# A change to a kernel

A Trainium2 kernel in raw Bass. Each change is traced through the code before it is run; then its result is given, and at the end why.

## The inputs

From the reference program:

~~~python
kernel_name = 'mk_adaln_attn_ffn_d1_seqx_r4_40f01f'
~~~

The reference program's inputs, by name, type and shape:

~~~text
x: float32 [2, 1024, 256]
fside_16xSxS_0: float32 [16, 1024, 1024]
cond_64: float32 [2, 64]
mask_BxS_bk0: bool [2, 1024]
L0_cond_g_in: float32 [256]
L0_cond_null_attn_bias: float32 [16]
L0_cond_Wq: float32 [256, 1024]
L0_cond_Wkv: float32 [256, 128]
L0_cond_Wo: float32 [1024, 256]
L0_cond_g_out: float32 [256]
L0_attn_Wq: float32 [32, 256]
L0_attn_bq: float32 [32]
L0_attn_Wk: float32 [32, 256]
L0_attn_bk: float32 [32]
L0_attn_Wv: float32 [256, 256]
L0_attn_bv: float32 [256]
L0_attn_gamma: float32 [1]
L0_cond2_wt: float32 [8, 256]
L0_cond2_wg: float32 [8, 64]
L0_cond2_w_gate: float32 [8, 256, 128]
L0_cond2_w_up: float32 [8, 256, 128]
L0_cond2_w_down: float32 [8, 128, 256]
L0_cond2_sw_gate: float32 [256, 256]
L0_cond2_sw_up: float32 [256, 256]
L0_cond2_sw_down: float32 [256, 256]
L0_ffn_w_router: float32 [256]
L0_ffn_w_block: float32 [256, 256]
~~~

## The kernel

This version passes the check below. Parts that the changes do not touch are left out, as marked.

~~~python
from contextlib import ExitStack
import concourse.bass as bass
from concourse import mybir
F32 = mybir.dt.float32
BF16 = mybir.dt.bfloat16
U8 = mybir.dt.uint8
ALU = mybir.AluOpType
ACT = mybir.ActivationFunctionType
AX_X = mybir.AxisListType.X
P = 128
B, N, D = 2, 1024, 256
TB = N // P
NT = B * TB
KD = D // P
CH = 512
NC_ = B * N // CH
H1, DH = 16, 64
NP1 = H1 // 2
H2, DQ, DV = 8, 4, 32
# ... lines 20 to 31 left out
I32 = mybir.dt.int32
# ... lines 33 to 77 left out
def program(nc, x, bias1, cond, mask, g_in, null_bias, wq1, wkv1, wo1, g_out, wq2T, bq2, wk2T, bk2, wv2T,
            bv2, gamma, wtT, wgT, w_gate, w_up, w_down, sw_gate, sw_up, sw_down, w_router, w_block, out):
    top = ExitStack()
    with top:
# ... lines 82 to 85 left out
        def tensor(stack, name, shape, dt=F32):
            return stack.enter_context(nc.sbuf_tensor(once(name), shape, dt))
        def psum(stack, name, shape, dt=F32):
            return stack.enter_context(nc.psum_tensor(once(name), shape, dt))
        sems = [0]
        def sem(stack, name):
            sems[0] += 1
            return stack.enter_context(nc.semaphore(name))
# ... lines 94 to 160 left out
        early_keys = tensor(top, "early_keys", [1, 1], mybir.dt.int32)
# ... lines 162 to 167 left out
        def mix_all():
            with ExitStack() as s2:
                V2 = tensor(s2, "V2", [P, NT, H2 * DV])
                OB = tensor(s2, "OB", [P, NT, H2 * DV])
                parts_dram = [nc.dram_tensor(f"parts_{n}", (3, H2 * DQ, B * N), BF16).ap() for n in "qk"]
                with ExitStack() as st:
                    W2 = [tensor(st, f"W2{n}", [P, KD, H2 * DQ]) for n in "qk"]
                    b2 = [tensor(st, f"b2{n}", [H2 * DQ, 1]) for n in "qk"]
                    Wv = tensor(st, "Wv", [P, KD, D])
                    bv_b = tensor(st, "bv_b", [P, D])
                    QF = [tensor(st, f"QF{n}", [H2 * DQ, B * N]) for n in "qk"]
                    RF = tensor(st, "RF", [H2 * DQ, B * N])
                    PA = [tensor(st, f"PA{n}", [H2 * DQ, 3, B * N], BF16) for n in "qk"]
# ... lines 181 to 188 left out
                    s_parts = [sem(st, f"s_parts{n}") for n in "qk"]
# ... lines 190 to 195 left out
                    def _(sp):
# ... lines 197 to 200 left out
                        sp.dma_start(bv_b[:, :], bv2.rearrange("(a n) -> a n", a=1).broadcast_to([P, D])).then_inc(s_w, 16)
# ... lines 202 to 206 left out
                    def _(pe):
# ... lines 208 to 218 left out
                        for n in range(2):
                            for c in range(NC_):
# ... lines 221 to 223 left out
                                for k in range(KD):
                                    mm = pe.matmul(psQ[m % 2][0:H2 * DQ, :], W2[n][:, k, :], FT[:, k, c * CH:(c + 1) * CH],
# ... lines 226 to 242 left out
                    def _(dve):
                        chain, after, count = own_results(dve, s_dve)
                        dve.wait_ge(s_w, 96)
                        for n in range(2):
                            for c in range(NC_):
                                dve.wait_ge(s_q, n * NC_ + c + 1)
                                dve.tensor_scalar(QF[n][:, c * CH:(c + 1) * CH], psQ[(n * NC_ + c) % 2][0:H2 * DQ, :],
                                                  b2[n][:, 0:1], float(DQ) ** -0.5 if n == 0 else 1.0,
# ... lines 251 to 261 left out
                        for t in range(NT):
                            dve.wait_ge(s_v, t + 1)
                            dve.tensor_tensor(V2[:, t, :], psV[t % 2][:, 0:D], bv_b[:, :], ALU.add).then_inc(s_vc, 1)
                with ExitStack() as st:
# ... lines 266 to 269 left out
                    KS = DQ * 6
# ... lines 271 to 311 left out
                    def _(sp):
                        def load(i):
                            for b in range(B):
                                wait(sp, s_done, (i - 1) * NU + (b + 1) * TB)
                                row = 0
                                for n, first in PAIRS:
                                    sp.dma_start(QA[b][row:row + n * DQ, :],
                                                 parts_dram[0][0:n, bass.ds(i * DQ, DQ), b * N:(b + 1) * N]
                                                 ).then_inc(qk_loaded[b], 16)
                                    for c in range(n):
                                        sp.dma_start(KA[b][row + c * DQ:row + (c + 1) * DQ, :],
                                                     parts_dram[1][first, bass.ds(i * DQ, DQ), b * N:(b + 1) * N]
                                                     ).then_inc(qk_loaded[b], 16)
                                    row += n * DQ
# ... lines 326 to 453 left out
                with ExitStack() as st:
                    gam = tensor(st, "gam", [P, 1])
# ... lines 456 to 459 left out
                    def _(sp):
                        sp.dma_start(gam[:, :], gamma.rearrange("(a n) -> a n", a=1).broadcast_to([P, 1])).then_inc(s_g, 16)
                    @blk.vector
                    def _(dve):
                        dve.wait_ge(s_g, 16)
                        for c in range(4):
                            s = slice(4 * c, 4 * c + 4)
                            dve.scalar_tensor_tensor(out=A[:, s, :], in0=OB[:, s, :], scalar=gam[:, 0:1], in1=A[:, s, :],
# ... lines 468 to 472 left out
        def mix_few():
# ... lines 474 to 479 left out
            with ExitStack() as st:
# ... lines 481 to 565 left out
                def _(pe):
# ... lines 567 to 576 left out
                    def project(n, hh):
                        for k in range(KD):
                            mm = pe.matmul(projected(n, hh)[:, :], W2x[n][:, k, hh, :], FT2[:, k, :],
# ... lines 580 to 584 left out
                    for n in range(2):
                        for hh in range(2):
                            for k in range(KD):
                                mm = pe.matmul(psT[0][:, 2 * n + hh:2 * n + hh + 1], W2x[n][:, k, hh, :], FTn[:, k, 0:1],
# ... lines 589 to 602 left out
                    def scores(s):
# ... lines 604 to 606 left out
                        for q in range(2):
                            for x, j in enumerate(js):
                                rows = slice(32 * j, 32 * j + DQ)
# ... lines 610 to 618 left out
                    for i in range(NR):
                        for k in range(KD):
                            mm = pe.matmul(psO[i // 2][:, (i % 2) * D:(i % 2 + 1) * D], FT2[:, k, i * P:(i + 1) * P],
                                           Wv2[:, k, :], start=k == 0, stop=k == KD - 1)
                        if i % 2:
                            mm.then_inc(s_v, 1)
                    for k in range(KD):
                        mm = pe.matmul(psT[0][:, 0:D], FTn[:, k, :], Wv2[:, k, :], start=k == 0, stop=k == KD - 1)
# ... lines 627 to 634 left out
                    for s in range(NSP + 2):
# ... lines 636 to 660 left out
                        if s == 5:
                            pe.wait_ge(z_dve, 3)
                            pe.matmul(psZ[:, :], ones8[:, :], M0[:, :, :].rearrange("h b d -> h (b d)"),
# ... lines 664 to 686 left out
                def _(act):
# ... lines 688 to 691 left out
                    for hh in range(2):
                        act.wait_ge(s_k, hh + 1)
                        act.activation(KE[:, hh, :], projected(1, hh)[:, :], ACT.Identity,
                                       bias=b2x[1][:, hh:hh + 1]).then_inc(s_ke, 1)
# ... lines 696 to 778 left out
                def _(dve):
                    chain, after, count = own_results(dve, s_dve)
                    dve.wait_ge(few_w, 16 * FEW_W)
                    chain(dve.tensor_scalar(b2h[:, :], b2x[0][:, :], float(DQ) ** -0.5, None, ALU.mult))
# ... lines 783 to 785 left out
                    def queries(hh):
                        dve.wait_ge(s_q, hh + 1)
                        dve.tensor_scalar(QE[:, hh, :], projected(0, hh)[:, :], float(DQ) ** -0.5, b2h[:, hh:hh + 1],
# ... lines 789 to 791 left out
                    chain(dve.scalar_tensor_tensor(out=QN[:, :], in0=psT[0][:, 0:2], scalar=float(DQ) ** -0.5, in1=b2h[:, :],
                                                   op0=ALU.mult, op1=ALU.add))
                    chain(dve.tensor_tensor(KN[:, :], psT[0][:, 2:4], b2x[1][:, :], ALU.add), True)
                    for hh in range(2):
                        chain(dve.tensor_scalar(QNb[:, hh, :], BD[:, hh, :], QN[:, hh:hh + 1], None, ALU.mult))
                        ins = dve.tensor_scalar(KNb[:, hh, :], BD[:, hh, :], KN[:, hh:hh + 1], None, ALU.mult)
# ... lines 798 to 827 left out
                    for g in range(2):
                        dve.wait_ge(s_v, g + 1)
                        dve.tensor_tensor(V2[:, 2 * g:2 * g + 2, :], psO[g][:, :].rearrange("p (i d) -> p i d", d=D),
                                          bv_b[:, :].unsqueeze(1).broadcast_to([P, 2, D]), ALU.add).then_inc(s_ve, 1)
                    dve.wait_ge(s_vn, 1)
                    dve.tensor_tensor(Vn[:, :], psT[0][:, 0:D], bv_b[:, :], ALU.add).then_inc(s_vne, 1)
                    def weights(g):
# ... lines 835 to 842 left out
                        chain(dve.tensor_scalar(rg[:, two, hs], rg[:, two, hs], gam[:, 0:1], None, ALU.mult), True)
# ... lines 844 to 856 left out
                    for s in range(NSP + 2):
# ... lines 858 to 893 left out
                        if s == 3:
# ... lines 895 to 899 left out
                            dve.tensor_tensor(M0[:, :, :], M0[:, :, :], mask8[:, :].unsqueeze(1).broadcast_to([H2, B, D]),
                                              ALU.mult).then_inc(z_dve, 1)
                        if s == 5:
                            dve.wait_ge(z_pe, 4)
                            chain(dve.scalar_tensor_tensor(out=CB[:, 0, :], in0=psZ[:, 0:D],
                                                           scalar=gam[:, 0:1], in1=A[:, 0, :], op0=ALU.mult, op1=ALU.add))
                            dve.scalar_tensor_tensor(out=CB[:, 1, :], in0=psZ[:, D:2 * D],
                                                     scalar=gam[:, 0:1], in1=A[:, 0, :], op0=ALU.mult, op1=ALU.add
# ... lines 908 to 913 left out
        def attend_few():
# ... lines 915 to 921 left out
            with ExitStack() as st:
                Wo = tensor(st, "Wo", [P, NP1, D])
                BI = tensor(st, "BI", [P, H1, WU])
# ... lines 925 to 927 left out
                NVd = tensor(st, "NVd", [P, NP1 * H1])
                ones16 = tensor(st, "ones16", [H1, P])
                xn = tensor(st, "xn", [P, NR, D])
                KT2 = tensor(st, "KT2", [P, B, W2])
                V1 = tensor(st, "V1", [P, NR, DH])
# ... lines 933 to 938 left out
                Pn = tensor(st, "Pn", [P, NR, H1])
                PnT = tensor(st, "PnT", [H1, NR * P])
                NVW = tensor(st, "NVW", [H1, D])
# ... lines 942 to 1000 left out
                def _(sp):
# ... lines 1002 to 1010 left out
                    sp.dma_start(Wq[:, :, 3 * P:], wq[:, :, 3 * P:]).then_inc(s_wqb, 16)
                    for g in range(1, 4):
                        bias(g)
                    for n, (w, bb) in enumerate(((wq2T, bq2), (wk2T, bk2))):
                        sp.dma_start(W2c[n][:, :, :, :, :], w.rearrange("(k p) (h j c) -> p k h j c", p=P, h=2, j=4)
                                     ).then_inc(few_w, 16)
                        sp.wait_ge(few_z, 1 + n)
                        for h in range(H2):
                            j = h % 4
                            sp.dma_start(b2x[n][32 * j:32 * j + DQ, h // 4:h // 4 + 1],
                                         bb[h * DQ:(h + 1) * DQ].rearrange("(c a) -> c a", a=1)).then_inc(few_w, 16)
                    sp.dma_start(Wv2[:, :, :], wv2T.rearrange("(k p) n -> p k n", p=P)).then_inc(few_w, 16)
                    sp.dma_start(bv_b[:, :], bv2.rearrange("(a n) -> a n", a=1).broadcast_to([P, D])).then_inc(few_w, 16)
                    sp.dma_start(gam[:, :], gamma.rearrange("(a n) -> a n", a=1).broadcast_to([P, 1])).then_inc(few_w, 16)
# ... lines 1025 to 1032 left out
                def _(pool):
# ... lines 1034 to 1040 left out
                    for n in range(2):
                        pool.memset(b2x[n][:, :], 0.0).then_inc(few_z, 1)
                    for n in range(2):
                        pool.memset(W2x[n][:, :, :, :], 0.0).then_inc(few_z, 1)
                    pool.memset(BD[:, :, :], 1.0).then_inc(few_z, 1)
                    pool.memset(mask8[:, :], 1.0).then_inc(few_z, 1)
                    pool.memset(ones8[:, :], 1.0).then_inc(few_z, 1)
                    pool.wait_ge(few_z, 7)
                    pool.affine_select(out=BD[:, :, :], in_=BD[:, :, :], compare_op=ALU.is_ge, fill=0.0, base=0,
                                       pattern=[[0, 2], [0, 2], [-32, 4]], channel_multiplier=1).then_inc(few_z, 1)
                    pool.wait_ge(few_z, 8)
                    pool.affine_select(out=BD[:, :, :], in_=BD[:, :, :], compare_op=ALU.is_ge, fill=0.0, base=DQ - 1,
                                       pattern=[[0, 2], [0, 2], [32, 4]], channel_multiplier=-1).then_inc(few_z, 1)
                    pool.wait_ge(few_z, 9)
                    for hh in range(2):
                        pool.memset(BD[:, hh, 4 * (1 - hh):4 * (2 - hh)], 0.0).then_inc(few_z, 1)
                    pool.affine_select(out=mask8[:, :], in_=mask8[:, :], compare_op=ALU.is_equal, fill=0.0, base=0,
                                       pattern=[[1, H2], [0, DV]], channel_multiplier=-1).then_inc(few_z, 1)
                    for d in range(ND):
                        p, b = d // B, d % B
                        U = UU[d % 3]
                        if d == 4:
                            pool.wait_ge(few_w, 16 * FEW_W)
                            for n in range(2):
                                for k in range(KD):
                                    ins = pool.tensor_copy(
                                        W2x[n][:, k, :, :].rearrange("p h (j r) -> p h j r", r=32)[:, :, :, 0:DQ],
                                        W2c[n][:, k, :, :, :])
# ... lines 1069 to 1079 left out
                def _(pe):
# ... lines 1081 to 1089 left out
                    for k in range(KD):
                        mm = pe.matmul(psS[2][:, :], Wx[:, k, 0:P], FT[:, k, 0:CH], start=k == 0, stop=k == KD - 1)
                    mm.then_inc(s_k, 1)
                    pe.wait_ge(s_wqa, 16)
                    def queries(p, to, n):
                        for k in range(KD):
                            mm = pe.matmul(to[:, 0:n], Wq[:, k, p * P:(p + 1) * P], FT[:, k, 0:n],
# ... lines 1097 to 1104 left out
                    def scores(d):
# ... lines 1106 to 1118 left out
                        for lo, w, qt in ((0, W1, 0), (W1, W2, 1)):
                            for he in range(2):
                                rows = slice(he * DH, (he + 1) * DH)
# ... lines 1122 to 1135 left out
                    for i in range(NR):
                        for k in range(KD):
                            mm = pe.matmul(psX[0][:, i * DH:(i + 1) * DH], FT[:, k, i * P:(i + 1) * P],
                                           Wx[:, k, P:P + DH], start=k == 0, stop=k == KD - 1)
                    mm.then_inc(s_v, 1)
                    for j in range(ND + 1):
# ... lines 1142 to 1146 left out
                        if j >= 1:
# ... lines 1148 to 1155 left out
                            for he in range(2):
                                to = psX[d % 2][he * DH:(he + 1) * DH, :]
# ... lines 1158 to 1163 left out
                            if nq < ND:
                                if j == 1:
                                    pe.wait_ge(s_wqb, 16)
                                for k in range(KD):
                                    mm = pe.matmul(psX[d % 2][:, KQ:CH], Wq[:, k, (nq // B) * P:(nq // B + 1) * P],
                                                   FT[:, k, (nq % B) * KQ:(nq % B + 1) * KQ],
                                                   start=k == 0, stop=k == KD - 1)
                            elif nq == ND:
                                pe.wait_ge(s_wo, 16)
                                pe.wait_ge(s_nvw, 1)
                                for p in range(NP1):
                                    mm = pe.matmul(psX[d % 2][0:H1, KQ:CH], NVd[:, p * H1:(p + 1) * H1], Wo[:, p, :],
# ... lines 1176 to 1194 left out
                    for i in range(NR):
                        mm = pe.transpose(psT[0][0:H1, i * P:(i + 1) * P], Pn[:, i, :], ident[:, :])
# ... lines 1197 to 1206 left out
                def _(act):
# ... lines 1208 to 1215 left out
                    act.activation(KT2[:, :, 1:W2], psS[2][:, :].rearrange("p (b n) -> p b n", b=B), ACT.Copy,
                                   scale=float(DH) ** -0.5).then_inc(s_ke, 1)
                    act.wait_ge(s_q0, 1)
                    act.copy(Q0[:, 0:2, :].rearrange("p a n -> p (a n)"), psX[0][:, :]).then_inc(s_qa, 1)
                    for j in range(-1, ND + 1):
# ... lines 1221 to 1238 left out
                        if j >= 1:
# ... lines 1240 to 1246 left out
                            if d + QPRE == ND:
                                act.copy(NVW[:, :], psX[d % 2][0:H1, KQ:CH]).then_inc(nvw_done, 1)
# ... lines 1249 to 1251 left out
                    act.copy(PnT[:, :], psT[0][0:H1, :]).then_inc(pnt_done, 1)
# ... lines 1253 to 1256 left out
                def _(dve):
# ... lines 1258 to 1284 left out
                    m8 = mask_b[:, :, :].bitcast(U8)
# ... lines 1286 to 1292 left out
                    for c in (0, W1):
                        chain(dve.tensor_copy(BI[:, :, c], nb_b[:, :]))
                    dve.tensor_scalar(KT2[:, :, 0], nkv_c[:, 0:1].broadcast_to([P, B]), float(DH) ** -0.5, None, ALU.mult
                                      ).then_inc(s_kn, 1)
                    dve.wait_ge(s_nvd, 1)
                    for he in range(2):
                        rows = slice(he * DH, (he + 1) * DH)
                        ins = dve.tensor_copy(NVd[rows, he::H1 + 2], nkv_c[rows, 1:2].broadcast_to([DH, NP1]))
# ... lines 1301 to 1314 left out
                    for j in range(-2, ND + 1):
# ... lines 1316 to 1339 left out
                        if d == 0:
                            dve.wait_ge(s_v, 1)
                            dve.tensor_copy(V1[:, :, :].rearrange("p i d -> p (i d)"), psX[0][:, 0:NR * DH]).then_inc(s_ve, 1)
# ... lines 1343 to 1354 left out
        def attend_all(s1):
            KT = tensor(s1, "KT", [G + 1, B * N])
            V1 = tensor(s1, "V1", [P, NT, DH])
            NSC = tensor(s1, "NSC", [P, H1, B, TB])
            nv_b = tensor(s1, "nv_b", [P, DH])
            causal = tensor(s1, "causal", [P, P])
            with ExitStack() as st:
                Wkv = tensor(st, "Wkv", [P, KD, 2 * DH])
                Wq = tensor(st, "Wq", [P, KD, H1 * DH])
                Gn = tensor(st, "Gn", [P, KD, H1])
                prod = tensor(st, "prod", [P, KD, H1, DH])
                nk_b = tensor(st, "nk_b", [P, DH])
                nb_b = tensor(st, "nb_b", [P, H1])
                mask_w = tensor(st, "mask_w", [G + 1, B * N // 4], mybir.dt.int32)
# ... lines 1369 to 1387 left out
                psN = psum(st, "psN", [P, NT, H1])
                blk = st.enter_context(nc.Block())
                @blk.sync
                def _(sp):
# ... lines 1392 to 1396 left out
                    sp.dma_start(Wq[:, :, :], wq1.rearrange("(k p) n -> p k n", p=P)).then_inc(s_w, 16)
# ... lines 1398 to 1400 left out
                def _(act):
                    small = [(nk_b[:, :], cond[0:1, :].broadcast_to([P, G])),
                             (nv_b[:, :], cond[1:2, :].broadcast_to([P, G])),
                             (nb_b[:, :], null_bias.rearrange("(a h) -> a h", a=1).broadcast_to([P, H1])),
# ... lines 1405 to 1420 left out
                def _(pool):
# ... lines 1422 to 1427 left out
                    for k in range(KD):
                        pool.tensor_tensor(prod[:, k, :, :], Wq[:, k, :].rearrange("p (h d) -> p h d", h=H1),
                                           nk_b[:, :].unsqueeze(1).broadcast_to([P, H1, DH]), ALU.mult
                                           ).then_inc(s_prod, 1)
                @blk.vector
                def _(dve):
# ... lines 1434 to 1449 left out
                    chain(dve.tensor_scalar(nb_b[:, :], nb_b[:, :], -1.0, None, ALU.mult))
# ... lines 1451 to 1454 left out
                    for c in range(2):
                        dve.wait_ge(s_v, c + 1)
                        chain(dve.tensor_copy(V1[:, c * TB:(c + 1) * TB, :],
                                              psV[:, c, :].rearrange("p (t d) -> p t d", d=DH)))
                    dve.wait_ge(s_ns, 1)
                    for b in range(B):
                        chain(dve.scalar_tensor_tensor(
                            out=NSC[:, :, b, :].rearrange("p h t -> p t h"), in0=psN[:, b * TB:(b + 1) * TB, :],
                            scalar=-float(DH) ** -0.5, in1=nb_b[:, :].unsqueeze(1).broadcast_to([P, TB, H1]),
                            op0=ALU.mult, op1=ALU.add))
                @blk.tensor
                def _(pe):
# ... lines 1467 to 1478 left out
                    for c in range(NC_):
                        if c >= 2:
                            pe.wait_ge(s_kcopy, c - 1)
                        for k in range(KD):
                            mm = pe.matmul(psK[c % 2][0:DH, :], Wkv[:, k, 0:DH], FT[:, k, c * CH:(c + 1) * CH],
                                           start=k == 0, stop=k == KD - 1)
                        mm.then_inc(s_k, 1)
                    for t in range(NT):
                        for k in range(KD):
                            mm = pe.matmul(psV[:, t // TB, (t % TB) * DH:(t % TB + 1) * DH],
                                           FT[:, k, t * P:(t + 1) * P], Wkv[:, k, DH:2 * DH],
# ... lines 1490 to 1498 left out
            def attend_in(s_at, kb0):
# ... lines 1500 to 1511 left out
                with ExitStack() as st:
# ... lines 1513 to 1522 left out
                    tmp = [tensor(st, f"tmp{b}", [P, nq, DH]) for b in range(B)]
                    ON = [tensor(st, f"ON{s}", [P, B, nq, 2 * DH]) for s in range(UNR)]
                    psS = [psum(st, f"psS{i}", [P, 2 * CH]) for i in range(2)]
                    psT = [psum(st, f"psTt{i}", [P, 4, P]) for i in range(2)]
                    psO = [psum(st, f"psO{b}", [P, TB, DH]) for b in range(B)]
# ... lines 1528 to 1567 left out
                    def _(pool):
                        with pool.Fori(0, LOOPS) as i:
                            for j in range(-2, NU + 5):
# ... lines 1571 to 1578 left out
                                if 0 <= e < NU and units[e]["last"] and units[e]["b"] == B - 1:
# ... lines 1580 to 1582 left out
                                    for b in range(B):
                                        pool.tensor_tensor(tmp[b][:, :, :],
                                                           nv_b[:, :].unsqueeze(1).broadcast_to([P, nq, DH]),
                                                           en[:, g, b, :].unsqueeze(2).broadcast_to([P, nq, DH]),
# ... lines 1587 to 1698 left out
                    def _(dve):
# ... lines 1700 to 1706 left out
                        with dve.Fori(0, LOOPS) as i:
                            at = 0
                            for j in range(-2, NU + 5):
                                if j + 1 < NU and j >= -1:
                                    while at <= units[j + 1]["ring"]:
                                        item = ring[at]
                                        dve.wait_ge(s_done, i * NR + at + 1 + NR)
                                        if item[0] == "q":
                                            _, s, b = item
                                            for he in range(2):
                                                ins = dve.tensor_scalar(qT[s][he][0:DH, b, :],
                                                                        psS[at % 2][he * DH:(he + 1) * DH, 0:NQ],
                                                                        float(DH) ** -0.5, None, ALU.mult)
# ... lines 1720 to 1750 left out
                                if 0 <= e < NU and units[e]["last"] and units[e]["b"] == B - 1:
# ... lines 1752 to 1768 left out
                                        dve.wait_ge(t_done[v["slot"]], i * per_slot[v["slot"]] + v["n"]
                                                    - per_slot[v["slot"]] + CR["t"])
                                    for b in range(B):
                                        ins = dve.tensor_tensor(ON[s][:, b, :, he * DH:(he + 1) * DH], tmp[b][:, :, :],
                                                                rs[:, g, b, :].unsqueeze(2).broadcast_to([P, nq, DH]),
                                                                ALU.mult)
                                    ins.then_inc(fin_done, 1)
                                for h in steps[j]:
                                    if h["slot"] == 1:
                                        copy_out(dve, i, h, dve.tensor_copy)
                with ExitStack() as st:
                    y0 = tensor(st, "y0", [P, D])
                    tiles = [b * TB + qt for b in range(B) for qt in range(kb0, TB)]
                    Wo = tensor(st, "Wo", [P, NP1, D])
                    g_out_b = tensor(st, "g_out_b", [P, D])
                    s_wo = sem(st, "s_wo")
                    nvT = tensor(st, "nvT", [P, P])
                    nv_c = tensor(st, "nv_c", [P, 1])
                    s_nv = sem(st, "s_nv")
                    s_nvT = sem(st, "s_nvT")
                    s_y = sem(st, "s_y")
                    s_e = sem(st, "s_e")
                    s_dve = sem(st, "s_dve")
                    s_var = sem(st, "s_var")
                    s_std = sem(st, "s_std")
                    s_n = sem(st, "s_n")
                    s_a = sem(st, "s_a")
                    psY = [psum(st, f"psY{i}", [P, CH]) for i in range(4)]
                    blk = st.enter_context(nc.Block())
                    todo = tiles + ([0] if kb0 else [])
                    same = [b * TB + qt for b in range(B) for qt in range(kb0)][1:]
                    @blk.sync
                    def _(sp):
                        sp.dma_start(g_out_b[:, :], g_out.rearrange("(a h) -> a h", a=1).broadcast_to([P, D])).then_inc(s_wo, 16)
                        sp.dma_start(Wo[:, :, :], wo1.rearrange("(k p) n -> p k n", p=P)).then_inc(s_wo, 16)
                        for c in range(2):
                            sp.dma_start(nv_c[c * DH:(c + 1) * DH, :], cond[1:2, :].rearrange("a d -> d a")).then_inc(s_nv, 16)
                        sp.wait_ge(s_nv, 32)
                    @blk.tensor
                    def _(pe):
                        pe.wait_ge(s_wo, 32)
                        for n, t in enumerate(todo):
                            if n >= 4:
                                pe.wait_ge(s_e, n - 3)
                            null = n >= len(tiles)
                            if null:
                                pe.wait_ge(s_nvT, 1)
                            for k in range(NP1):
                                w = nvT[:, :] if null else OT[:, k, t * P:(t + 1) * P]
                                mm = pe.matmul(psY[n % 4][:, 0:D], w, Wo[:, k, :], start=k == 0, stop=k == NP1 - 1)
                            mm.then_inc(s_y, 1)
                    @blk.scalar
                    def _(act):
                        for n, t in enumerate(todo):
                            act.wait_ge(s_y, n + 1)
                            act.copy(A[:, t, :], psY[n % 4][:, 0:D]).then_inc(s_e, 1)
                        act.wait_ge(s_var, 1)
                        act.activation(std[:, :], half_v[:, :], ACT.Sqrt).then_inc(s_std, 1)
                        if kb0:
                            act.wait_ge(s_a, len(todo))
                            for t in same:
                                act.copy(A[:, t, :], A[:, 0, :])
                    @blk.gpsimd
                    def _(pool):
                        for n, t in enumerate(todo):
                            pool.wait_ge(s_n, n + 1)
                            pool.tensor_tensor(A[:, t, :], A[:, t, :], g_out_b[:, :], ALU.mult).then_inc(s_a, 1)
                    @blk.vector
                    def _(dve):
                        chain, after, count = own_results(dve, s_dve)
                        dve.wait_ge(s_nv, 32)
                        dve.tensor_copy(nvT[:, :], nv_c[:, 0:1].broadcast_to([P, P])).then_inc(s_nvT, 1)
                        for n, t in enumerate(todo):
                            dve.wait_ge(s_e, n + 1)
                            chain(dve.bn_stats(stats[:, t, :], A[:, t, :]))
                        after()
                        for t in todo:
                            chain(dve.bn_aggr(mv[:, t, :], stats[:, t, :]))
                        rstd_steps(dve, s_var, s_std, chain, after)
                        for t in todo:
# ... lines 1849 to 1866 stand in the diff
            s_id = sem(st, "s_id")
            s_seen = sem(st, "s_seen")
            blk = st.enter_context(nc.Block())
            @blk.sync
            def _(sp):
                sp.dma_start(mask_w[:, :, :], mask.unsqueeze(0)).then_inc(s_m, 16)
                xv = x.rearrange("b (t p) d -> p (b t) d", p=P)
                for b in range(B):
                    late_t = slice(b * TB + TB - 2, b * TB + TB)
                    sp.dma_start(X[:, late_t, :], xv[:, late_t, :]).then_inc(s_xr, 16)
                wkv = wkv1.rearrange("(k p) n -> p k n", p=P)
                sp.dma_start(Wx[:, :, 0:DH], wkv[:, :, 0:DH]).then_inc(s_wx, 16)
                sp.dma_start(Wx[:, :, DH:3 * DH], wkv[:, :, :]).then_inc(s_wx, 16)
                sp.dma_start(Wq[:, :, 0:3 * P], wq1.rearrange("(k p) n -> p k n", p=P)[:, :, 0:3 * P]).then_inc(s_wqa, 16)
            @blk.scalar
            def _(act):
                act.dma_start(g_in_c[:, :], g_in.rearrange("(k p) -> p k", p=P), allow_slow_non_contiguous=True).then_inc(s_small, 16)
                for he in range(2):
                    act.dma_start(nkv_c[he * DH:(he + 1) * DH, :], cond.rearrange("r d -> d r"),
                                  allow_slow_non_contiguous=True).then_inc(s_small, 16)
                act.dma_start(nb_b[:, :], null_bias.rearrange("(a h) -> a h", a=1).broadcast_to([P, H1])).then_inc(s_small, 16)
                act.dma_start(mask_b[:, :, :], mask[:, (TB - 2) * P // 4:].unsqueeze(0).broadcast_to([P, B, 2 * P // 4])
                              ).then_inc(s_mask, 16)
            @blk.gpsimd
            def _(pool):
                pool.memset(ident[:, :], 0.0).then_inc(s_id, 1)
                pool.memset(wt32[:, :, :], 0.0)
                pool.memset(wg32[:, :], 0.0)
                pool.wait_ge(s_id, 1)
                pool.affine_select(out=ident[:, :], in_=ident[:, :], compare_op=ALU.not_equal, fill=1.0,
                                   base=0, pattern=[[-1, P]], channel_multiplier=1)
            @blk.vector
            def _(dve):
                dve.wait_ge(s_m, 16)
                dve.tensor_reduce(seen[:, :], mask_w[:, :, 0:(TB - 2) * P // 4], mybir.AxisListType.XY, ALU.max
                                  ).then_inc(s_seen, 1)
                dve.wait_ge(s_seen, 1)
                dve.tensor_scalar(early_keys[:, :], seen[:, :], 0.0, None, ALU.is_gt)
# ... lines 1905 to 1927 stand in the diff
                    sp.wait_ge(s_small, 16 * N_SMALL)
                    sp.wait_ge(s_mask, 16)
                    sp.wait_ge(s_wx, 32)
                    sp.wait_ge(s_wqa, 16)
            with ExitStack() as s1:
                attend_all(s1)
            mix_all()
            with ExitStack() as st:
                PZ = tensor(st, "PZ", [P, D + 1])
                blk = st.enter_context(nc.Block())
                @blk.gpsimd
                def _(pool):
                    pad_row(pool, PZ)
                @blk.sync
# ... lines 1942 to 1948 stand in the diff
            s_ys = [sem(s3, f"s_ys{i}") for i in range(RING)]
            Y = tensor(s3, "Y", [P, NT, D])
            WB = tensor(s3, "WB", [P, KD, D])
            s_wb = sem(s3, "s_wb")
            with ExitStack() as st:
                TT = CH // P
                NS_ = SM // P
                JOBS = [(c, m) for c in range(NC_) for m in range(NS_)]
                NJ = len(JOBS)
                SA = tensor(st, "SA", [P, CH])
                LK = [tensor(st, f"LK{i}", [P, CH]) for i in range(2)]
                HH = [tensor(st, f"HH{i}", [P, CH]) for i in range(2)]
                LT = tensor(st, "LT", [P, CH])
                cgs = tensor(st, "cgs", [P, 1])
                L = tensor(st, "L", [P, NT, E])
                R1 = tensor(st, "R1", [P, NT])
                EQ = tensor(st, "EQ", [P, NT, E])
                best = tensor(st, "best", [P, NT])
                top_s = tensor(st, "top_s", [P, 2, NT])
                MM = tensor(st, "MM", [P, 2, NT, E])
                MS = tensor(st, "MS", [P, NT, E])
                tri = tensor(st, "tri", [P, E, E])
                upper = tensor(st, "upper", [P, P])
                ones = tensor(st, "ones", [P, P])
                same = tensor(st, "same", [P, E])
                earlier = tensor(st, "earlier", [P, NT, E])
                exp_i = tensor(st, "exp_i", [P, NT], I32)
                exp_f = tensor(st, "exp_f", [P, NT])
                first_w = tensor(st, "first_w", [P, E])
                fill_f = tensor(st, "fill_f", [P, NT])
                blk_i = tensor(st, "blk_i", [1, NBK], I32)
                blk_f = tensor(st, "blk_f", [1, NBK])
                TOT = tensor(st, "TOT", [P, P])
                CMP = tensor(st, "CMP", [P, E, NT])
                BEF = tensor(st, "BEF", [P, E, E])
                nbk = tensor(st, "nbk", [P, E])
                bof = tensor(st, "bof", [P, E])
                SLB = tensor(st, "SLB", [P, NT, E])
                SL = tensor(st, "SL", [P, 2, NT, E])
                SF = tensor(st, "SF", [P, 2, NT])
                SI = tensor(st, "SI", [P, 2, NT], I32)
                EBC = tensor(st, "EBC", [1, NBK, E])
                EBF = tensor(st, "EBF", [1, NBK])
                EBI = tensor(st, "EBI", [1, NBK], I32)
                XB = [tensor(st, f"XB{i}", [P, SUB, D + 1]) for i in range(RING)]
                YB = [tensor(st, f"YB{i}", [P, SUB, D]) for i in range(RING)]
                IB = tensor(st, "IB", [P, NBK, SUB], I32)
                XT = [tensor(st, f"XT{i}", [P, KD, SLOTS]) for i in range(2)]
                HT = [tensor(st, f"HT{i}", [P, SLOTS]) for i in range(2)]
                YR = [tensor(st, f"YR{i}", [P, TT, 2, D]) for i in range(2)]
                wr_c = tensor(st, "wr_c", [P, KD])
                wr_m = tensor(st, "wr_m", [P, KD, P])
                SR = tensor(st, "SR", [P, B, N])
                SC = tensor(st, "SC", [P, NT])
                low = tensor(st, "low", [P, P])
                one_b = tensor(st, "one_b", [P, 1], BF16)
                GT = [[tensor(st, f"GT{i}{q}", [P, (TB - q) * P], BF16) for q in range(TB)] for i in range(1)][0]
                eqj = tensor(st, "eqj", [P, 4, P])
                cnt = tensor(st, "cnt", [P, NT, 2])
                need = tensor(st, "need", [P, TB])
                rank = tensor(st, "rank", [P, NT])
                sel = tensor(st, "sel", [P, NT])
                nsel = tensor(st, "nsel", [P, NT])
                GE = X
                Z = WGU[:, :, :, :].rearrange("p k e m -> p (k e m)").rearrange("p (t d) -> p t d", d=D)
                psG = [psum(st, f"psG{i}", [P, CH]) for i in range(2)]
                psU = [psum(st, f"psU{i}", [P, CH]) for i in range(2)]
                psY = [psum(st, f"psY{i}", [P, TT, D]) for i in range(2)]
                s_con = sem(st, "s_con")
                s_same = sem(st, "s_same")
                s_earlier = sem(st, "s_earlier")
                s_tr = sem(st, "s_tr")
                s_fa = sem(st, "s_fa")
                s_fd = sem(st, "s_fd")
                s_lte = sem(st, "s_lte")
                s_dve = sem(st, "s_dve")
                s_pe = sem(st, "s_pe")
                PE_GUIDED, PE_LOGITS, PE_TURNED, PE_TOTAL, PE_PLACES = 1, 2, 3, 4, 5
                s_route = sem(st, "s_route")
                GUIDES, READ, SHIFTED, MARKED, TOTALS, SLOTTED, SLOT_IDS, EXPERT_IDS = range(1, 9)
# ... lines 2029 to 2079 left out
                def used(i, b):
# ... lines 2081 to 2312 left out
                def _(act):
# ... lines 2314 to 2321 left out
                    for i in range(NBK + 3):
# ... lines 2323 to 2335 left out
                        if b >= 0:
                            act.wait_ge(bd_done, b + 1)
                            if b >= RING:
                                act.wait_ge(s_ys[b % RING], used(b % RING, b - RING))
# ... lines 2340 to 2516 left out
def kernel(**inputs):
# ... lines 2518 to 2522 left out
    for name, short in _NAMES.items():
# ... lines 2524 to 2527 left out
        if a.dtype == np.bool_:
            a = a.view(np.int32)
# ... lines 2530 to 2535 left out
~~~

## The check

Each version is built for the chip and then run in the instruction-level simulator with its race detector on. The run must end, and the outputs must be finite and agree with the reference within bounds. A version can fail by a data race, a semaphore race, a deadlock, NaN or inf, wrong values, a read of memory that it has not written, or a refusal by the build. The simulator fills memory that was never written with NaN and refuses most reads of bytes that still belong to an earlier tile.

## Change 1, to the kernel above

~~~diff
--- before.py
+++ after.py
@@ -1849,18 +1849,17 @@
                             dve.tensor_scalar(A[:, t, :], A[:, t, :], mv[:, t, 0:1], rstd[:, t:t + 1],
                                               ALU.subtract, ALU.mult).then_inc(s_n, 1)
             attend_in(s1, 0)
-        sf = ExitStack()
-        Wx = tensor(sf, "Wx", [P, KD, 3 * DH])
-        Wq = tensor(sf, "Wq", [P, KD, H1 * DH])
-        mask_b = tensor(sf, "mask_b", [P, B, 2 * P // 4], mybir.dt.int32)
-        nb_b = tensor(sf, "nb_b", [P, H1])
-        nkv_c = tensor(sf, "nkv_c", [P, 2])
+        def first_operands(stack):
+            return (tensor(stack, "Wx", [P, KD, 3 * DH]), tensor(stack, "Wq", [P, KD, H1 * DH]),
+                    tensor(stack, "mask_b", [P, B, 2 * P // 4], mybir.dt.int32), tensor(stack, "nb_b", [P, H1]),
+                    tensor(stack, "nkv_c", [P, 2]))
         s_small = sem(top, "s_small")
         s_mask = sem(top, "s_mask")
         s_wx = sem(top, "s_wx")
         s_wqa = sem(top, "s_wqa")
         N_SMALL = 4
         with ExitStack() as st:
+            Wx, Wq, mask_b, nb_b, nkv_c = first_operands(st)
             mask_w = tensor(st, "mask_w", [1, B, N // 4], mybir.dt.int32)
             seen = tensor(st, "seen", [1, 1])
             s_m = sem(st, "s_m")
@@ -1905,23 +1904,7 @@
         early = nc.values_load(early_keys[0:1, 0:1], min_val=0, max_val=1)
         free = nc.snapshot_sems()
         sems[0] = 0
-        with nc.If(early == 0):
-            with sf:
-                W2c = [tensor(sf, f"W2c{n}", [P, KD, 2, 4, DQ]) for n in "qk"]
-                W2x = [tensor(sf, f"W2x{n}", [P, KD, 2, P]) for n in "qk"]
-                b2x = [tensor(sf, f"b2x{n}", [P, 2]) for n in "qk"]
-                b2h = tensor(sf, "b2h", [P, 2])
-                Wv2 = tensor(sf, "Wv2", [P, KD, D])
-                bv_b = tensor(sf, "bv_b", [P, D])
-                gam = tensor(sf, "gam", [P, 1])
-                BD = tensor(sf, "BD", [P, 2, H2])
-                mask8 = tensor(sf, "mask8", [H2, D])
-                ones8 = tensor(sf, "ones8", [H2, P])
-                attend_few()
-                mix_few()
-        used, sems[0] = sems[0], 0
-        nc.restore_sems(free)
-        with nc.Else():
+        with nc.If(early != 0):
             with nc.Block() as blk:
                 @blk.sync
                 def _(sp):
@@ -1942,7 +1925,24 @@
                 def _(sp):
                     pad_slots(sp, PZ)
                     sp.wait_ge(s_pre, 16)
-        for n in range(used - sems[0]):
+        general, sems[0] = sems[0], 0
+        nc.restore_sems(free)
+        with nc.Else():
+            with ExitStack() as sf:
+                first_operands(sf)
+                W2c = [tensor(sf, f"W2c{n}", [P, KD, 2, 4, DQ]) for n in "qk"]
+                W2x = [tensor(sf, f"W2x{n}", [P, KD, 2, P]) for n in "qk"]
+                b2x = [tensor(sf, f"b2x{n}", [P, 2]) for n in "qk"]
+                b2h = tensor(sf, "b2h", [P, 2])
+                Wv2 = tensor(sf, "Wv2", [P, KD, D])
+                bv_b = tensor(sf, "bv_b", [P, D])
+                gam = tensor(sf, "gam", [P, 1])
+                BD = tensor(sf, "BD", [P, 2, H2])
+                mask8 = tensor(sf, "mask8", [H2, D])
+                ones8 = tensor(sf, "ones8", [H2, P])
+                attend_few()
+                mix_few()
+        for n in range(max(general - sems[0], 0)):
             sem(top, f"spare{n}")
         with ExitStack() as s3:
             W2 = tensor(s3, "W2", [P, 2, NT])
~~~

### Trace

Step 1. The hunks in order.
- Hunk 1a removes the outer `sf = ExitStack()` and its five SBUF tensors Wx, Wq, mask_b, nb_b, nkv_c, and adds a function `first_operands(stack)` that makes the same five in the same order.
- Hunk 1b opens the routing `st` with `Wx, Wq, mask_b, nb_b, nkv_c = first_operands(st)`, ahead of mask_w and seen.
- Hunk 2 removes the few-keys branch from `nc.If(early == 0)` and puts the general branch under `nc.If(early != 0)`.
- Hunk 3a saves the general semaphore count as `general` and restores the free semaphores.
- Hunk 3b puts the few-keys branch under `nc.Else()` with a new `sf`, calls `first_operands(sf)` with its result dropped, then allocates W2c through ones8 as before.
- Hunk 3c makes the spare count `max(general - sems[0], 0)`.
No PSUM tensor, matmul, shape or wait value is edited.

Step 2. Which Python objects does `attend_few` read after hunk 1? `attend_few` is a nested function of `program`, and its printed lines use `Wx[:, k, 0:P]`, `Wq[:, k, p * P:(p + 1) * P]`, `nkv_c[:, 0:1]`, `nb_b[:, :]` and `mask_b[:, :, :].bitcast(U8)`. The assignment in hunk 1b sits in the body of `program`, so the closure finds those names. `attend_all` binds its own local Wq and nb_b, which does not rebind the outer ones. The few-keys branch therefore addresses the handles made in the routing `st`, which are the handles that the early DMAs wrote.

Step 3. Those handles were released when `st` closed. Can another tensor take their bytes before the few-keys branch reads them? Per partition, Wx is 2*192*4 = 1536 bytes, Wq is 2*1024*4 = 8192, mask_b is 2*64*4 = 512, nb_b is 64 and nkv_c is 8, about 10.1 KiB with any padding besides. Between the close of `st` and the branch, the printed code has `values_load`, `snapshot_sems` and the sem counter; early_keys belongs to `top`. At build time the general branch then allocates and releases its tensors through s1, s2 and st. At run time it does not execute when the few-keys branch does, so its build-time use of those bytes cannot overwrite them.

Step 4. Inside the few-keys branch, does W2c land on Wx? The first call there is `first_operands(sf)`, which makes five tensors with the same shapes and order. The live set on entry is the top-level set, as it was when the routing `st` opened: the s1, s2, PZ and routing stacks have closed. With scoped allocation from an unchanged base, the new five occupy the old five's bytes, and W2c starts after nkv_c as it did before. The allocator itself is not printed; this depends on an equal free state giving equal addresses.

Step 5. Is the dropped result a read of unwritten memory? The reserved handles are never read or written. Reads go by old handles over bytes that DMAs wrote: `sp.dma_start(Wx[:, :, 0:DH]...)`, `Wx[:, :, DH:3 * DH]`, `Wq[:, :, 0:3 * P]`, `g_in_c`, both halves of `nkv_c`, `nb_b` and `mask_b`. The last quarter of Wq is written in the few-keys branch by `sp.dma_start(Wq[:, :, 3 * P:], ...).then_inc(s_wqb, 16)` and read after `pe.wait_ge(s_wqb, 16)`. Each byte has a writer under the name its reader uses. No new handle has to carry data.

Step 6. The routing `st` may close while the Wx and Wq DMAs are still in flight, since the only DMA that the vector block waits for is the one on s_m. Does the general branch then overwrite a DMA target? Its first block, now inside the If, still has `sp.wait_ge(s_small, 16 * N_SMALL)`, with N_SMALL = 4 matching one g_in_c, two nkv_c and one nb_b DMA, 64 in all. It also waits s_mask at 16, s_wx at 32 for two DMAs, and s_wqa at 16. The Trainium skill's DMA page says that only the full increment proves the data landed, and these are full counts. Both DMAs on s_wx are awaited by their sum, so no partial count satisfies 32. The guard moved with its branch, and `attend_all` follows the block.

Step 7. Few-keys side of the same DMAs: `pe.wait_ge(s_wqa, 16)` is printed before the Wq reads, and the s_wx, s_small and s_mask waits fall in omitted lines of `attend_few`. The diff edits none of them, and the semaphores belong to `top`, allocated before the snapshot. Restoring the snapshot cannot hand them out again. Does the reserved tensor or W2c bring a new writer near an in-flight target? The bytes after nkv_c, taken by W2c and the tensors that follow it, overlap the old mask_w and seen; mask_w's DMA was awaited by `dve.wait_ge(s_m, 16)` and seen was consumed before early_keys was formed. That overlap existed with the old layout as well, and its DMA completion is enforced by the printed wait.

Step 8. The branch condition. `early` is loaded with min 0 and max 1 from an `is_gt` result. Value 0 went to few-keys and still does, now through the Else; value 1 goes to the general branch. The sense is not inverted.

Step 9. Semaphores. Suppose few-keys takes f and general takes g beyond the snapshot. Previously, after general, f - g spares moved the pool to max(f, g). Now the pool stands at f after the Else, and `max(general - sems[0], 0)` adds g - f. With example values f = 60, g = 90, it adds 30; with f = 90, g = 60, it adds none. Later semaphores such as `s_ys`, `s_wb` and `s_con` avoid everything either branch dirtied. `sems[0]` is zeroed before each branch: once after the snapshot and once in `general, sems[0] = sems[0], 0`, whose right side is evaluated first. The Else starts from `restore_sems(free)`, so both branches draw from the same set, and only one runs. Could the count overrun the pool? The need is max(f, g) plus later ones, as before; spares now may be held from a larger g, and neither count can be formed from the printed lines.

Step 10. Names and space. `once(name)` is partly unseen, but names such as `Wq`, `nb_b`, `bv_b` and `gam` were already requested more than once in one build, so a repeat of Wx and mask_b is the same kind of request. The variable `used` is no longer assigned here; the later `def used(i, b)` is its own definition, and `general` has no other printed use. Peak SBUF is unaltered: routing holds the five plus mask_w and seen as before, general holds none of the five as before, and few-keys holds the five plus W2c onward as before.

Step 11. Neighbours of the moved blocks. The pad block still ends with `sp.wait_ge(s_pre, 16)` in the general branch. No engine instruction is added, and instruction operands keep their dtype and memory. The order of instructions inside each branch is unchanged, so no wait is lost.

Step 12. The riskiest new access is the few-keys read of Wx and Wq through handles released with `st`. The reservation `first_operands(sf)` before W2c closes it, with the remaining doubt in the unseen allocator and in any handle-lifetime check. No fault follows from the printed lines, and the forecast is a pass.

Verdict before the run: it passes the check (chance of passing: 84 in 100).

### Result

The version passed the check. It also gave the right result on a Trainium2 chip.

## Why change 1 passed

A near version read memory that it had not written, or went out of bounds:

~~~text
RuntimeError: Attempt to read data for sbuf tensor mask_b_2 (id: 102) accessed memory that's potentially conflicting with
  - mask_b_1 (line 87, 
~~~

From that version to this one:

~~~diff
--- before.py
+++ after.py
@@ -1930,5 +1930,5 @@
         with nc.Else():
             with ExitStack() as sf:
-                Wx, Wq, mask_b, nb_b, nkv_c = first_operands(sf)
+                first_operands(sf)
                 W2c = [tensor(sf, f"W2c{n}", [P, KD, 2, 4, DQ]) for n in "qk"]
                 W2x = [tensor(sf, f"W2x{n}", [P, KD, 2, P]) for n in "qk"]
~~~

The easiest break was in the few-keys branch, which needs operands loaded before the branch was chosen. Their tensors were released with the routing `st`, and `attend_few` must still read those bytes. Two lines hold this. `Wx, Wq, mask_b, nb_b, nkv_c = first_operands(st)` leaves `program`'s names on the handles that the DMAs wrote. The bare `first_operands(sf)` takes the same space again, so that `W2c` and later tensors fall beyond it.

The near version differs only in assigning that second call. `mask_b` then named a new tensor that no instruction had written, and its first reported read, of `mask_b_2`, was refused as "potentially conflicting with" `mask_b_1`, whose bytes the DMA had filled. The message shows that the two handles share bytes, and that the simulator ties written data to the handle. That rule comes from the message and the check's statement about bytes of an earlier tile.

The general branch may reuse these bytes because its first block waits for full counts: 64 on `s_small`, 16 on `s_mask`, 32 on `s_wx` and 16 on `s_wqa`. The DMA page says that only a full count proves the data landed. The few-keys branch's own semaphores, with `max(general - sems[0], 0)` spares added where the general branch took more, keep later semaphores clear of either branch's.

The trace in hindsight. The forecast was right. Steps 2, 4 and 5 decided it: old names for the data, a second allocation only as reservation. Step 5 has one false figure: `Wq[:, :, 3 * P:]` is columns 384 to 1023 of 1024, which is 640 columns or five eighths of Wq, not its last quarter. The two DMAs still cover all of Wq, so the step's conclusion stands. Recounted: 1536 + 8192 + 512 + 64 + 8 = 10312 bytes, about 10.1 KiB; four small DMAs give 64; spares, where the general branch took more, bring the pool to the larger of the two counts. Step 4 assumed that an equal free state gives equal addresses, and step 12 left a handle-lifetime check open. The pass settles that old handles may be read here; the near message shows the overlap for `mask_b`. Step 7 rested on omitted waits in `attend_few`, and step 10 on the partly unseen `once`; the passing run raised no fault over either.

To carry over. When scoped tensors are released and allocated again to carry data across a branch, check which handle wrote the bytes and which handle each later read uses, and that a reservation of the same shapes in the same order precedes any new tensor.
